# A change to a kernel

A Trainium2 kernel in Tile for eight cores. Each change is traced through the code before it is run; then its result is given, and at the end why.

## The inputs

From the reference program:

~~~python
kernel_name = 'mk_conv_attn_hybrid_d2_conv_nchw256_52d0c3'
~~~

The reference program's inputs, by name, type and shape, before any split over the cores:

~~~text
x: bfloat16 [1, 256, 48, 48]
L0_conv_Wq: bfloat16 [256, 256]
L0_conv_bq: bfloat16 [256]
L0_conv_Wk: bfloat16 [256, 256]
L0_conv_bk: bfloat16 [256]
L0_conv_Wv: bfloat16 [256, 256]
L0_conv_bv: bfloat16 [256]
L0_conv_Wo: bfloat16 [256, 256]
L0_conv_bo: bfloat16 [256]
L1_attn_W0: bfloat16 [256, 256]
L1_attn_b0: bfloat16 [256]
L1_attn_Ws: bfloat16 [256, 64]
L1_attn_bs: bfloat16 [64]
L1_attn_Wqkv: bfloat16 [256, 768]
L1_attn_bqkv: bfloat16 [768]
L1_attn_Wout: bfloat16 [256, 256]
L1_attn_bout: bfloat16 [256]
L1_ffn_Wg: bfloat16 [256, 8]
L1_ffn_bg: bfloat16 [8]
L1_ffn_W1: bfloat16 [8, 256, 1024]
L1_ffn_b1: bfloat16 [8, 1024]
L1_ffn_W2: bfloat16 [8, 1024, 256]
L1_ffn_b2: bfloat16 [8, 256]
~~~

## The kernel

This version passes the check below. Parts that the changes do not touch are left out, as marked.

~~~python
import concourse.bass as bass
import concourse.tile as tile
from concourse import mybir
from concourse.masks import make_identity
ACT = mybir.ActivationFunctionType
ALU = mybir.AluOpType
AX = mybir.AxisListType
F32 = mybir.dt.float32
BF = mybir.dt.bfloat16
I32 = mybir.dt.int32
U32 = mybir.dt.uint32
PSUM = bass.MemoryType.PSUM
GROUPS = [list(range(8))]
NPX = 2304
CAP = 128
LIMIT = 2.0 * (8.0 * 60.0) ** 2 / 1.05
T = 288
NQ = 1152
TT = 96
# ... lines 20 to 25 left out
def kernel(tc, ins, outs):
    nc = tc.nc
    X = ins["x"].rearrange("a c h w -> (a c) (h w)")
    OUT = outs[0].rearrange("a c h w -> (a c) (h w)")
    w = {k: ins[k][:] for k in ins}
    def vec(name):
        return w[name].rearrange("(a n) -> a n", a=1)
    with tc.tile_pool(name="const", bufs=1) as cp, tc.tile_pool(name="work", bufs=1) as wk, tc.tile_pool(name="psT", bufs=1, space=PSUM) as pt:
        def pj(shape, dt=F32):
            return pt.tile(shape, dt, name="pj", tag="pj")
# ... lines 36 to 40 left out
        nc.scalar.dma_start(out=rows_e[2:6, :].rearrange("p (d n) -> p d n", d=2), in_=w["L0_conv_bq"].rearrange("(a b n) -> a b n", b=1, n=64).broadcast_to([4, 2, 64]))
        bvb = cp.tile([128, 256], BF, name="bvb")
        nc.scalar.dma_start(out=bvb[:], in_=vec("L0_conv_bv").broadcast_to([128, 256]))
        nhalf = cp.tile([128, 3, 1], F32, name="nhalf")
        nc.vector.memset(nhalf[:], -0.5)
        xs = cp.tile([128, 2, NPX], BF, name="xs")
        for off, n, a in XCH:
            nc.sync.dma_start(out=xs[:, :, off:off + n], in_=X[:, off:off + n].rearrange("(k p) n -> p k n", p=128))
        wz = cp.tile([128, 512], BF, name="wz")
        nc.vector.memset(wz[:], 0.0)
        idb = cp.tile([128, 128], BF, name="idb")
        make_identity(nc, idb[:])
# ... lines 53 to 56 left out
        def load2(name, n, eng):
            t = cp.tile([128, 2, n], BF, name="ld_" + name)
            eng.dma_start(out=t[:], in_=w[name].rearrange("(k p) n -> p k n", p=128))
# ... lines 60 to 67 left out
        xc = cp.tile([128, 2, 2 * SH + T], BF, name="xc")
        nc.sync.dma_start(out=xc[:, :, 0:SH], in_=X[:, bass.ds(pid * SH + SH, SH)].rearrange("(k p) n -> p k n", p=128))
        nc.sync.dma_start(out=xc[:, :, 2 * SH:2 * SH + T], in_=X[:, bass.ds(pid * T, T)].rearrange("(k p) n -> p k n", p=128))
        nc.sync.dma_start(out=xc[:, :, SH:2 * SH], in_=X[:, 0:SH].rearrange("(k p) n -> p k n", p=128))
# ... lines 72 to 77 stand in the diff
        def vview(t, i):
            return t[:, i, 256:516].rearrange("p (h d) -> p h d", h=4)
        for t in (kvo, kvs):
            for i in range(2):
                nc.gpsimd.memset(vview(t, i)[:, :, 64:65], 1.0)
        wo_n = load2("L0_conv_Wo", 256, nc.sync)
        w0_n = load2("L1_attn_W0", 256, nc.sync)
# ... lines 85 to 87 left out
        wg_n = load2("L1_ffn_Wg", 8, nc.sync)
# ... lines 89 to 91 left out
        def loadrow(name, n):
            t = cp.tile([1, n], BF, name="row_" + name)
            nc.sync.dma_start(out=t[:], in_=vec(name))
            return t
        bo_r = loadrow("L0_conv_bo", 256)
# ... lines 97 to 103 stand in the diff
        w2 = cp.tile([128, 8, 8, 256], BF, name="w2")
        junk = wk.tile([128, 512], BF, name="junk")
        stc = wk.tile([128, 4], F32, name="stc")
        aacc = [wk.tile([128, 2], F32, name="aacc%d" % c) for c in range(len(XCH) - 1)] + [stc[:, 2:4]]
# ... lines 108 to 112 left out
        for c, (off, n, a) in enumerate(XCH):
            nc.scalar.activation(junk[:, 0:a], xs[:, 1, off:off + a], ACT.Copy, scale=1.0 / NPX, accum_out=aacc[c][:, 0:1])
            nc.scalar.activation(junk[:, 0:a], xs[:, 1, off:off + a], ACT.Square, scale=1.0 / 48.0, accum_out=aacc[c][:, 1:2])
            m = (n + 511) // 512
            for j in range(m):
                nc.vector.bn_stats(b0st[:, blk, :], xs[:, 0, off + j * (n // m):off + (j + 1) * (n // m)])
                blk += 1
            nc.vector.bn_stats(b1st[:, c, :], xs[:, 1, off + a:off + n])
        for d, b in ((stc, b0st), (st1, b1st)):
            nc.vector.bn_aggr(d[:, 0:2], b[:])
            nc.vector.scalar_tensor_tensor(d[:, 1:2], d[:, 0:1], d[:, 0:1], d[:, 1:2], ALU.mult, ALU.add)
        xn = cp.tile([128, 2, 2 * SH + T], BF, name="xn")
# ... lines 125 to 127 left out
        wkT = cp.tile([128, 2, 256], BF, name="wkT")
        wvT = cp.tile([128, 2, 256], BF, name="wvT")
        woT = cp.tile([128, 2, 256], BF, name="woT")
        w0T = cp.tile([128, 2, 256], BF, name="w0T")
# ... lines 132 to 138 stand in the diff
        bq2r = cp.tile([1, 768], BF, name="bq2r")
        woutm = cp.tile([128, 2, 4, 256], BF, name="woutm")
        mask4 = cp.tile([128, 4, 64], BF, name="mask4")
        osb = wk.tile([128, QT, 64], BF, name="osb")
        sel0 = cp.tile([8, 128], BF, name="sel0")
        iot = cp.tile([TT, 3, 8], F32, name="iot")
        cap = cp.tile([TT, CAP], BF, name="cap")
        ut = cp.tile([TT, TT], BF, name="ut")
        idw = cp.tile([TT, 3, TT + 8], BF, name="idw")
        idf = cp.tile([128, 128], F32, name="idf")
        with tc.tile_pool(name="psA", bufs=2, space=PSUM) as pa, tc.tile_pool(name="pexp", bufs=7) as pe:
            def big(shape=(128, 2, 512), dt=F32):
                return pa.tile(list(shape), dt, name="s", tag="s")
            def warm(n, ps, rhs):
                for _ in range(n):
                    nc.tensor.matmul(ps[:, 0, 0:rhs.shape[-1]], wz[:, 0:128], rhs, start=True, stop=True)
            def transpose_w(dst, src, eng, ps):
                for co in range(2):
                    for ci in range(2):
                        nc.tensor.transpose(ps[:, ci, co * 128:(co + 1) * 128], src[:, co, ci * 128:(ci + 1) * 128], idb[:])
                eng(dst[:], ps[:])
            op = pa.tile([128, 3, 512], F32, name="o", tag="o", bufs=1)
            wps = big()
            warm(13, wps, wz[:])
            warm(4, wps, xs[:, 0, XCH[2][0]:XCH[2][0] + 512])
            ps = pj([128, 6])
            nc.tensor.matmul(ps[:], rows_e[:], idb[:6, :6], start=True, stop=True)
# ... lines 166 to 168 left out
            for c in range(len(XCH) - 1):
                nc.tensor.matmul(gps[:, 2:4], gmf, aacc[c][:], start=c == 0, stop=False, skip_group_check=True)
            nc.tensor.matmul(gps, gmf, stc[:], start=False, stop=False, skip_group_check=True)
            nc.tensor.matmul(gps[:, 2:4], gmb[:], st1[:], start=False, stop=True, skip_group_check=True)
# ... lines 173 to 175 left out
            nc.vector.tensor_tensor(ve[:], gs[:, :, 0:1], gs[:, :, 0:1], ALU.mult)
            nc.vector.scalar_tensor_tensor(ve[:], gs[:, :, 1:2], 1e-5, ve[:], ALU.add, ALU.subtract)
# ... lines 178 to 219 left out
            with tc.collective(replica_groups=GROUPS, shared_outs=kvg, sems=2) as cc:
                incs = [cc.remote_dma_broadcast_einops(kvg[i], kvo[:, i, :], remote_sem=cc.sems[i], repeat="R p f -> S p R f") for i in range(2)]
                for i in range(2):
                    cc.wait_inc(cc.sems[i], incs[i], acquire=[kvg[i]])
# ... lines 224 to 263 left out
            work = {}
            def wo_T():
# ... lines 266 to 269 left out
                for co in range(2):
                    for m in range(2):
                        nc.tensor.transpose(ps[:, m, co * 128:(co + 1) * 128], wop[:, co, m * 128:(m + 1) * 128], idb[:])
                nc.vector.tensor_copy(woT[:], ps[:])
            ksq = xs[:].rearrange("p k n -> p (k n)").rearrange("p (i n) -> p i n", n=256)
# ... lines 275 to 279 left out
            def squares():
# ... lines 281 to 283 left out
                nc.gpsimd.tensor_tensor(qsq[:], qdf, qdf, ALU.mult)
                nc.gpsimd.tensor_tensor(ksq[:, 0:2], kvs[:, :, 0:256], kvs[:, :, 0:256], ALU.mult)
                for a in range(2):
                    nc.gpsimd.tensor_tensor(ksq[:, 2 + 8 * a:10 + 8 * a], kvg[a][:, :, 0:256], kvg[a][:, :, 0:256], ALU.mult)
            def norms(part):
                if part == 0:
                    nps.append(pj([128, 128]))
                    for t in range(QT):
                        nc.tensor.matmul(nps[0][:, 72 + t:73 + t], qsq[:, t * 128:(t + 1) * 128], ones[:, 0:1], start=True, stop=True)
# ... lines 293 to 295 left out
                if part == 2:
                    nc.vector.tensor_reduce(nrm[:, 0:1], nps[0][:, 0:72], AX.X, ALU.max)
                    nc.vector.tensor_reduce(nrm[:, 1:2], nps[0][:, 72:81], AX.X, ALU.max)
            def bound():
                ps = pj([1, 2, 128])
                for c in range(2):
                    nc.tensor.matmul(ps[:, c, :], nrm[:, c:c + 1], idf[:], start=True, stop=True)
                m2 = wk.tile([1, 2, 1], F32, name="m2")
                nc.vector.tensor_reduce(m2[:], ps[:], AX.X, ALU.max)
                pr = wk.tile([1, 1], F32, name="pr")
                nc.vector.tensor_tensor(pr[:], m2[:, 0, :], m2[:, 1, :], ALU.mult)
                nc.vector.tensor_single_scalar(flag[:], pr[:], LIMIT, ALU.is_le)
            def fold_s():
                ps = pj([128, 2, 64])
# ... lines 310 to 316 stand in the diff
                    nc.tensor.matmul(ps[:], b0c[:, k:k + 1], ws_n[:, k, :], start=k == 0, stop=k == 1)
                nc.vector.tensor_tensor(bws[:], ps[:], bs_r[:], ALU.add)
                ps = pj([TT, 64])
                nc.tensor.matmul(ps[:], ones[0:1, 0:TT], bws[:], start=True, stop=True)
                nc.vector.tensor_copy(bwsb[:], ps[:])
            def fold_qkv(c, m):
                ps = pj([128, 384])
                for k in range(2):
                    nc.tensor.matmul(ps[:], w0T[:, k, c * 128:(c + 1) * 128], wqkv_n[:, k, m * 384:(m + 1) * 384], start=k == 0, stop=k == 1)
                nc.vector.tensor_copy(wq2[:, c, m * 384:(m + 1) * 384], ps[:])
            def fold_bq(m):
                ps = pj([1, 384])
                for k in range(2):
                    nc.tensor.matmul(ps[:], b0c[:, k:k + 1], wqkv_n[:, k, m * 384:(m + 1) * 384], start=k == 0, stop=k == 1)
                nc.vector.tensor_tensor(bq2r[:, m * 384:(m + 1) * 384], ps[:], bqkv_r[:, m * 384:(m + 1) * 384], ALU.add)
            def late_cols():
                ps = pj([128, 66], BF)
                nc.tensor.transpose(ps[:], rows[:], idb[:66, :66])
                nc.vector.tensor_copy(cols[:], ps[:, 0:64])
                nc.vector.tensor_copy(b0c[:], ps[:, 64:66])
            def late_const():
                make_identity(nc, idf[:])
# ... lines 339 to 342 left out
                for b in range(4):
                    r = slice(b * 32, b * 32 + 32)
                    nc.gpsimd.tensor_copy(woutm[r, :, b, :], wout_n[r, :, :])
                nc.gpsimd.memset(sel0[:], 0.0)
                nc.gpsimd.memset(sel0[0:1, :], 1.0)
# ... lines 348 to 351 left out
                cap_i = cp.tile([TT, CAP], I32, name="cap_i")
                nc.gpsimd.iota(cap_i[:], pattern=[[1, CAP]], base=1, channel_multiplier=0)
                nc.gpsimd.tensor_copy(cap[:], cap_i[:])
                nc.gpsimd.memset(ut[:], 1.0)
                nc.gpsimd.affine_select(out=ut[:], in_=ut[:], compare_op=ALU.is_gt, fill=0.0, base=0, pattern=[[1, TT]], channel_multiplier=-1)
                for i in range(3):
                    nc.gpsimd.tensor_copy(idw[:, i, 0:TT], idb[0:TT, 0:TT])
            work[14] = [squares]
# ... lines 360 to 369 stand in the diff
                nc.scalar.activation(p[:], ss.pop(n)[:], ACT.Exp, scale=0.125)
                if n + 2 < NSLOT:
                    ss[n + 2] = scores(n + 2)
                pv(n, p)
                for f in work.get(n, ()):
                    f()
            safe = nc.values_load(flag[0:1, 0:1], min_val=0, max_val=1)
            with tc.If(safe < 1):
# ... lines 378 to 381 left out
                with tc.For_i(0, 18, 1) as t:
                    nc.vector.tensor_copy(kc[:], kva[:, bass.ds(t, 1), :])
                    for j in range(QT):
                        s = big()
                        for r in range(2):
                            h = slice(r * 64, r * 64 + 64)
                            nc.tensor.matmul(s[:, r, 0:256], qdf[h, j * 128:(j + 1) * 128], kc[h, 0, 0:256], start=True, stop=True)
                        nc.vector.tensor_reduce(mt[:, j, :], s[:, :, 0:256], AX.XY, ALU.max)
# ... lines 390 to 394 left out
                ps = pj([128, 128], BF)
                nc.tensor.transpose(ps[:], nm[:].rearrange("p a b -> p (a b)"), idb[:])
# ... lines 397 to 402 left out
                nc.vector.tensor_tensor(pick[:], pick[:], nmt[:].broadcast_to([128, QT, 128]), ALU.mult)
                pf = pick[:].rearrange("p t n -> p (t n)")
                nc.vector.memset(o[:], 0.0)
                with tc.For_i(0, 18, 1) as t:
                    nc.vector.tensor_copy(kc[:], kva[:, bass.ds(t, 1), :])
                    for co in range(2):
                        for c in (0, 4, 8):
                            m = min(4, QT - c)
                            q = slice(c * 128, (c + m) * 128)
                            s = big()
                            for r in range(2):
                                h = slice(r * 64, r * 64 + 64)
                                nc.tensor.matmul(s[:, r, 0:m * 128], kc[h, 0, co * 128:(co + 1) * 128], qdf[h, q], start=True, stop=False)
                                nc.tensor.matmul(s[:, r, 0:m * 128], ones[h, :], pf[h, q], start=False, stop=True)
                            p = pe.tile([128, 2, 512], BF, name="p")
                            nc.scalar.activation(p[:, :, 0:m * 128], s[:, :, 0:m * 128], ACT.Exp, scale=0.125)
                            for r in range(2):
                                v0 = 256 + (2 * co + r) * 65
                                for x in range(m):
                                    j = c + x
                                    b, y = (0, j) if j < 7 else (2, j - 7)
                                    nc.tensor.matmul(o[:, b, y * 65:y * 65 + 65], p[:, r, x * 128:(x + 1) * 128], kc[:, 0, v0:v0 + 65], start=False, stop=False, skip_group_check=True)
# ... lines 425 to 428 left out
            nc.scalar.copy(os_[:].rearrange(f), o[:, 1, 0:455])
            nc.vector.tensor_tensor(os_[:].rearrange(f), o[:, 0, 0:455], os_[:].rearrange(f), ALU.add)
            nc.vector.reciprocal(rd[:, 0:7], os_[:, :, 64:65])
# ... lines 432 to 498 stand in the diff
                sm = wk.tile([TT, 3, 1], F32, name="sm")
# ... lines 500 to 518 stand in the diff
                    nc.vector.scalar_tensor_tensor(smr[:, i, :], sm[:, i, :], -1.0, r1[:, i, :], ALU.mult, ALU.mult)
                    nc.vector.tensor_scalar(sw[:, i, :], se[:, i, :], sm[:, i, :], None, ALU.mult)
                    nc.vector.tensor_scalar(swr[:, i, :], se[:, i, :], smr[:, i, :], None, ALU.mult)
                    for c in (2, 0, 1):
                        lhsT = ones[0:TT, :] if c == 2 else x1[:, i, c * 128:(c + 1) * 128]
                        nc.tensor.matmul(zp[:, c, :], lhsT, (sw if c == 2 else swr)[:, i, :], start=i == 0 and c == 2, stop=i == 2 and c == 1, skip_group_check=True)
                zs = wk.tile([128, 192], BF, name="zs")
                vcopy(zs[:], zp[:].rearrange("p a b -> p (a b)"))
                zall = wk.tile([128, 8, 192], BF, name="zall")
                with tc.collective(replica_groups=GROUPS, shared_outs=[zall[:]], sems=1) as cc:
                    (recv,) = cc.sems
                    inc = cc.remote_dma_broadcast_einops(zall[:], zs[:], remote_sem=recv, repeat="R p f -> S p R f")
                    cc.wait_inc(recv, inc, acquire=[zall[:]])
                swT = wk.tile([64, T], BF, name="swT")
                ps = pm([64, T], BF)
# ... lines 534 to 540 stand in the diff
                for r in range(8):
                    nc.tensor.matmul(zsum[:].rearrange("p a b -> p (a b)"), idb[:], zall[:, r, 0:128], start=r == 0, stop=r == 7)
                den = wk.tile([128, 64], F32, name="den")
                nc.vector.tensor_scalar_add(den[:], dsum[:], 1e-9)
                db = wk.tile([1, 64], BF, name="db")
                scopy(db[:], dsum[0:1, :])
                zb = wk.tile([128, 2, 64], BF, name="zb")
                scopy(zb[:], zsum[:])
                rden = wk.tile([128, 1, 64], F32, name="rden")
# ... lines 550 to 564 stand in the diff
                sc = ph([128, 4, 64])
                for n in range(2):
                    nc.vector.tensor_tensor(qm[:, n], qps_[:, n:n + 1, :].broadcast_to([128, 4, 64]), mr[:], ALU.mult)
# ... lines 568 to 570 left out
                nc.vector.tensor_tensor(vT[:], vps[:], rden[:].broadcast_to([128, 2, 64]), ALU.mult)
                vw = wk.tile([128, 2, 2, 256], BF, name="vw")
                vwp = []
                for g in range(2):
                    ps = pm([128, 2, 256])
                    vwp.append(ps)
# ... lines 577 to 580 left out
                nc.vector.tensor_reduce(smx[:], sc[:], AX.X, ALU.max)
                sd = wk.tile([128, 4, 64], F32, name="sd")
                nc.vector.tensor_tensor(sd[:], sc[:], smx[:].broadcast_to([128, 4, 64]), ALU.subtract)
                scopy(vw[:, 0], vwp[0][:])
                nc.scalar.activation(sd[:], sd[:], ACT.Exp, scale=32.0 ** -0.5)
                scopy(vw[:, 1], vwp[1][:])
                nc.scalar.activation(dum[:, 1:2], sd[0:1, 0, 0:1], ACT.Gelu)
                sz = wk.tile([128, 4, 1], F32, name="sz")
                nc.vector.tensor_reduce(sz[:], sd[:], AX.X, ALU.add)
# ... lines 590 to 596 stand in the diff
                    nc.tensor.transpose(ps[:, g, :], sa[:, 2 * g:2 * g + 2, :].rearrange("p a b -> p (a b)"), idb[:])
                vcopy(aT[:], ps[:])
                mp = pm([64, 256])
                for g in range(2):
                    for n in range(2):
                        nc.tensor.matmul(mp[:], aT[:, g, n * 64:(n + 1) * 64], vw[:, g, n, :], start=g == 0 and n == 0, stop=g == 1 and n == 1)
                ms = wk.tile([64, 256], BF, name="ms")
# ... lines 604 to 637 stand in the diff
                for c in range(2):
                    nc.vector.tensor_tensor(m12[:, c], iot[:], i8f[:, :, c:c + 1].broadcast_to([TT, 3, 8]), ALU.is_equal)
                mask = wk.tile([TT, 3, 8], BF, name="mask")
# ... lines 641 to 648 stand in the diff
                    nc.tensor.matmul(rk[:, i, :], ut[:], mask[:, i, :], start=i == 0, stop=True)
                for i in range(3):
                    nc.tensor.matmul(rk[:, 3, :], ones[0:TT, 0:TT], mask[:, i, :], start=i == 0, stop=i == 2)
                s1 = wk.tile([TT, 3, 8], F32, name="s1")
                nc.vector.scalar_tensor_tensor(s1[:], rk[:, 0:3, :], 1.0, mask[:], ALU.add, ALU.mult)
# ... lines 654 to 755 stand in the diff
~~~

## The check

Each version is built for the chip and then run in the instruction-level simulator with its race detector on. The run must end, and the outputs must be finite and agree with the reference within bounds. A version can fail by a data race, a semaphore race, a deadlock, NaN or inf, wrong values, a read of memory that it has not written, or a refusal by the build. The simulator fills memory that was never written with NaN and refuses most reads of bytes that still belong to an earlier tile. Tile gives a tile its slot at its first write; tiles of one tag take their slots in the order in which the code first writes them, while other ready work may be reordered; a deadlock over slots is found when the kernel is built.

## Change 1, to the kernel above

~~~diff
--- before.py
+++ after.py
@@ -72,6 +72,8 @@
         xo = xc[:, :, 2 * SH:2 * SH + T]
         ones = cp.tile([128, 128], BF, name="ones")
         nc.gpsimd.memset(ones[:], 1.0)
+        one_r = cp.tile([1, T], BF, name="one_r")
+        nc.gpsimd.memset(one_r[:], 1.0)
         kvo = cp.tile([128, 2, 516], BF, name="kvo")
         kva = cp.tile([128, 18, 516], BF, name="kva")
         kvs, kvg = kva[:, 0:2], [kva[:, 2:10], kva[:, 10:18]]
@@ -97,7 +99,8 @@
         bout_r = loadrow("L1_attn_bout", 256)
         bs_r = loadrow("L1_attn_bs", 64)
         bqkv_r = loadrow("L1_attn_bqkv", 768)
-        bg_r = loadrow("L1_ffn_bg", 8)
+        bgb = cp.tile([TT, 8], BF, name="bgb")
+        nc.sync.dma_start(out=bgb[:], in_=vec("L1_ffn_bg").broadcast_to([TT, 8]))
         b2n = cp.tile([8, 256], BF, name="b2n")
         nc.sync.dma_start(out=b2n[:], in_=w["L1_ffn_b2"])
         w1 = cp.tile([128, 8, 2, 1024], BF, name="w1")
@@ -132,7 +135,9 @@
         cole = cp.tile([128, 6], F32, name="cole")
         cols = cp.tile([128, 64], F32, name="cols")
         b0c = cp.tile([128, 2], BF, name="b0c")
+        wsr = cp.tile([128, 2, 64], BF, name="wsr")
         wsf = cp.tile([128, 2, 64], BF, name="wsf")
+        wgf = cp.tile([128, 2, 8], BF, name="wgf")
         bws = cp.tile([1, 64], BF, name="bws")
         bwsb = cp.tile([TT, 64], F32, name="bwsb")
         wq2 = cp.tile([128, 2, 768], BF, name="wq2")
@@ -310,7 +315,12 @@
                 for c in range(2):
                     for k in range(2):
                         nc.tensor.matmul(ps[:, c, :], w0T[:, k, c * 128:(c + 1) * 128], ws_n[:, k, :], start=k == 0, stop=k == 1)
-                nc.vector.tensor_scalar_mul(wsf[:], ps[:], -1.0)
+                nc.vector.tensor_copy(wsr[:], ps[:])
+            def center(dst, src, n):
+                ps = pj([128, 1, n])
+                for k in range(2):
+                    nc.tensor.matmul(ps[:, 0, :], ones[:], src[:, k, :], start=k == 0, stop=k == 1)
+                nc.vector.scalar_tensor_tensor(dst[:], ps[:].broadcast_to([128, 2, n]), -1.0 / 256, src[:], ALU.mult, ALU.add)
             def fold_bs():
                 ps = pj([1, 64])
                 for k in range(2):
@@ -360,10 +370,10 @@
             for t in range(3):
                 work[32 + 2 * t] = [lambda t=t: norms(t)]
             work[40] = [bound]
-            late = [late_cols, late_const, wo_T, lambda: transpose_w(w0T, w0_n, nc.vector.tensor_copy, pj([128, 2, 256], BF)), fold_s, fold_bs]
+            late = [late_cols, late_const, wo_T, lambda: transpose_w(w0T, w0_n, nc.vector.tensor_copy, pj([128, 2, 256], BF)), fold_s, lambda: center(wsf, wsr, 64), fold_bs, lambda: center(wgf, wg_n, 8)]
             late += [lambda c=c, m=m: fold_qkv(c, m) for c in range(2) for m in range(2)] + [lambda: fold_bq(0), lambda: fold_bq(1)]
             for i, f in enumerate(late):
-                work.setdefault(12 + 5 * i, []).append(f)
+                work.setdefault(12 + 4 * i, []).append(f)
             ss = {0: scores(0), 1: scores(1)}
             for n in range(NSLOT):
                 p = pe.tile([128, 2, 512], BF, name="p")
@@ -432,67 +442,77 @@
             nc.vector.reciprocal(rd[:, 7:9], o2[:, :, 64:65])
             nc.vector.tensor_tensor(osb[:, 0:7], os_[:, :, 0:64], rd[:, 0:7].broadcast_to([128, 7, 64]), ALU.mult)
             nc.vector.tensor_tensor(osb[:, 7:9], o2[:, :, 0:64], rd[:, 7:9].broadcast_to([128, 2, 64]), ALU.mult)
-        with tc.tile_pool(name="psU", bufs=1, space=PSUM) as pu, tc.tile_pool(name="psB", bufs=2, space=PSUM) as pb, tc.tile_pool(name="ffn", bufs=2) as fp:
+        with tc.tile_pool(name="psB", bufs=2, space=PSUM) as pb, tc.tile_pool(name="psU", bufs=1, space=PSUM) as pu, tc.tile_pool(name="ffn", bufs=2) as fp:
             def pm(shape, dt=F32):
-                return pb.tile(shape, dt, name="m", tag="m", bufs=3)
-            def copy2(k, dst, src):
-                (nc.vector.tensor_copy, nc.scalar.copy)[k](dst, src)
+                return pb.tile(shape, dt, name="m", tag="m")
             def ph(shape, dt=F32):
-                return pb.tile(shape, dt, name="hp", tag="hp", bufs=3)
-            def warm2(n):
-                ps = ph([128, 256])
+                return pb.tile(shape, dt, name="hp", tag="hp")
+            def warm2(n, ps=None):
+                start = ps is None
+                if start:
+                    ps = ph([128, 256])[:]
                 for _ in range(n):
-                    nc.tensor.matmul(ps[:], wz[:, 0:128], wz[:, 0:256], start=True, stop=True)
-            tt = [pj([TT, 512]), pu.tile([TT, 512], F32, name="pu", tag="pu")]
+                    nc.tensor.matmul(ps, wz[:, 0:128], wz[:, 0:256], start=start, stop=True, skip_group_check=True)
+            pm([128, 512]), pm([128, 512]), ph([128, 512]), ph([128, 512])
+            tk = [pu.tile([128, 512], F32, name="tk%d" % i, tag="tk%d" % i) for i in range(2)]
+            accs = [pj([128, 512]), pu.tile([128, 512], F32, name="pu", tag="pu")]
             def ti(i):
-                return tt[i // 2][:, (i % 2) * 256:(i % 2) * 256 + 256]
+                return tk[i // 2][0:TT, (i % 2) * 256:(i % 2) * 256 + 256]
             def tok(i):
                 return slice(i * TT, (i + 1) * TT)
             def add_t(i, lhsT, rhs, stop=False):
                 nc.tensor.matmul(ti(i), lhsT, rhs, start=False, stop=stop, skip_group_check=True)
-            def stats(st, mv, r, each):
-                def eps_pow(t):
-                    nc.gpsimd.tensor_scalar_add(r[:, t], mv[:, t, 1:2], 1e-5)
-                    nc.gpsimd.tensor_tensor(r[:, t], r[:, t], nhalf[0:TT, t], ALU.pow)
+            def add_c(c, lhsT, rhs, start=False):
+                nc.tensor.matmul(accs[c][:, 0:T], lhsT, rhs, start=start, stop=False, skip_group_check=True)
+            def stats(st, mv, r):
+                def eps_pow(i):
+                    nc.gpsimd.tensor_scalar_add(r[:, i, :], mv[:, i, 1:2], 1e-5)
+                    nc.gpsimd.tensor_tensor(r[:, i, :], r[:, i, :], nhalf[0:TT, i, :], ALU.pow)
                 nc.vector.bn_stats(st[:, 0, :], ti(0))
                 nc.vector.bn_stats(st[:, 1, :], ti(1))
                 nc.vector.bn_aggr(mv[:, 0, :], st[:, 0, :])
-                if each:
-                    eps_pow(slice(0, 1))
+                eps_pow(0)
                 nc.vector.bn_stats(st[:, 2, :], ti(2))
                 nc.vector.bn_aggr(mv[:, 1, :], st[:, 1, :])
-                if each:
-                    eps_pow(slice(1, 2))
+                eps_pow(1)
                 nc.vector.bn_aggr(mv[:, 2, :], st[:, 2, :])
-                eps_pow(slice(2, 3) if each else slice(0, 3))
-            def turn(dst, src, eng, i):
-                ps = pm([128, 2, TT], BF)
+                eps_pow(2)
+            def turn(dst, src, eng, i, pool):
+                ps = pool([128, 2, TT], BF)
                 for k in range(2):
                     nc.tensor.transpose(ps[:, k, :], src[:, i, k * 128:(k + 1) * 128], idb[:TT, :TT])
-                eng(dst[:, :, tok(i)], ps[:])
+                return lambda: eng(dst[:, :, tok(i)], ps[:])
             vcopy, scopy = nc.vector.tensor_copy, nc.scalar.copy
-            order = tc.manual_schedule(engines={mybir.EngineType.PE, mybir.EngineType.Activation, mybir.EngineType.DVE})
-            with order:
+            engines = {mybir.EngineType.PE, mybir.EngineType.Activation, mybir.EngineType.DVE}
+            with tc.manual_schedule(engines=engines):
+                for i in range(3):
+                    for k in range(2):
+                        nc.tensor.matmul(ti(i)[:, k * 128:(k + 1) * 128], xo[:, k, tok(i)], idb[:], start=(i % 2 == 0 and k == 0), stop=False, skip_group_check=True)
+                    add_t(i, ones[0:1, 0:TT], bo_r[:])
+                for c in range(2):
+                    add_c(c, idb[:], xo[:, c, :], start=True)
+                    add_c(c, bo_r[:, c * 128:(c + 1) * 128], one_r[:])
+                warm2(5, tk[1][:, 256:512])
                 oT = wk.tile([128, 2, QT, 32], BF, name="oT")
                 for i in range(3):
-                    ps = pm([128, 3, 2, 32])
+                    ps = (pm, pm, ph)[i]([128, 3, 2, 32])
                     for t in range(3):
                         for a in range(2):
                             nc.tensor.matmul(ps[a * 64:(a + 1) * 64, t].rearrange("p m n -> p (m n)"), osb[:, 3 * i + t, :], idb[:, a * 64:(a + 1) * 64], start=True, stop=True)
                     (vcopy, scopy, vcopy)[i](oT[:, :, 3 * i:3 * i + 3, :].rearrange("p m t n -> p t m n"), ps[:])
-                for i in range(3):
-                    for k in range(2):
-                        nc.tensor.matmul(ti(i)[:, k * 128:(k + 1) * 128], xo[:, k, tok(i)], idb[:], start=(i % 2 == 0 and k == 0), stop=False, skip_group_check=True)
-                    add_t(i, ones[0:1, 0:TT], bo_r[:])
+                warm2(2)
                 for i in range(3):
                     for k in range(2):
                         add_t(i, oT[:, k, 3 * i:3 * i + 3, :].rearrange("p t n -> p (t n)"), woT[:, k, :])
+                for c in range(2):
+                    for k in range(2):
+                        add_c(c, woT[:, k, c * 128:(c + 1) * 128], oT[:, k].rearrange("p t n -> p (t n)"))
                 st1_ = wk.tile([TT, 3, 6], F32, name="ln1s")
                 mv1 = wk.tile([TT, 3, 2], F32, name="ln1m")
                 r1 = wk.tile([TT, 3, 1], F32, name="ln1r")
-                stats(st1_, mv1, r1, False)
+                stats(st1_, mv1, r1)
                 x1 = wk.tile([TT, 3, 256], BF, name="x1")
-                x1T = wk.tile([128, 2, T], BF, name="x1T")
+                tT = wk.tile([128, 2, T], BF, name="tT")
                 sl = wk.tile([TT, 3, 64], F32, name="sl")
                 mx = wk.tile([TT, 3, 1], F32, name="mx")
                 se = wk.tile([TT, 3, 64], BF, name="se")
@@ -500,19 +520,24 @@
                 smr = wk.tile([TT, 3, 1], F32, name="smr")
                 sw = wk.tile([TT, 3, 64], BF, name="sw")
                 swr = wk.tile([TT, 3, 64], BF, name="swr")
+                for c in range(2):
+                    scopy(tT[:, c, :], accs[c][:, 0:T])
+                warm2(6)
+                ps = ph([TT, 3, 64])
+                for i in range(3):
+                    for c in range(2):
+                        nc.tensor.matmul(ps[:, i, :], tT[:, c, tok(i)], wsf[:, c, :], start=c == 0, stop=c == 1)
                 for i in range(3):
                     nc.scalar.activation(x1[:, i, :], ti(i), ACT.Identity, bias=mv1[:, i, 0:1], scale=-1.0)
                 for i in range(3):
-                    turn(x1T, x1, (vcopy, scopy, vcopy)[i], i)
-                    ps = ph([TT, 64])
-                    for k in range(2):
-                        nc.tensor.matmul(ps[:], x1T[:, k, tok(i)], wsf[:, k, :], start=k == 0, stop=k == 1)
-                    nc.vector.scalar_tensor_tensor(sl[:, i, :], ps[:], r1[:, i, :], bwsb[:], ALU.mult, ALU.add)
+                    nc.vector.scalar_tensor_tensor(sl[:, i, :], ps[:, i, :], r1[:, i, :], bwsb[:], ALU.mult, ALU.add)
                     nc.vector.tensor_reduce(mx[:, i, :], sl[:, i, :], AX.X, ALU.max, negate=True)
                     nc.scalar.activation(se[:, i, :], sl[:, i, :], ACT.Exp, bias=mx[:, i, :], accum_out=sm[:, i, :])
                 for i in range(3):
                     add_t(i, ones[0:1, 0:TT], bout_r[:])
-                warm2(5)
+                for c in range(2):
+                    add_c(c, bout_r[:, c * 128:(c + 1) * 128], one_r[:])
+                warm2(8)
                 zp = pm([128, 3, 64])
                 for i in range(3):
                     nc.vector.reciprocal(sm[:, i, :], sm[:, i, :])
@@ -534,7 +559,7 @@
                 for i in range(3):
                     nc.tensor.transpose(ps[:, tok(i)], sw[:, i, :], idb[:TT, :TT])
                 scopy(swT[:], ps[:])
-                warm2(7)
+                warm2(14)
                 dsum, zsum = pm([128, 64]), pm([128, 2, 64])
                 for r in range(8):
                     nc.tensor.matmul(dsum[:], idb[:], zall[:, r, 128:192], start=r == 0, stop=r == 7)
@@ -550,15 +575,16 @@
                 nc.vector.reciprocal(rden[:, 0, :], den[:])
                 mr = wk.tile([128, 4, 64], F32, name="mr")
                 nc.vector.tensor_tensor(mr[:], mask4[:], rden[:].broadcast_to([128, 4, 64]), ALU.mult)
-                def qkv(j):
-                    ps = pm([128, 2, 64])
+                warm2(1)
+                def qkv(j, pool):
+                    ps = pool([128, 2, 64])
                     for n in range(2):
                         m = slice((2 * j + n) * 128, (2 * j + n + 1) * 128)
                         for k in range(2):
                             nc.tensor.matmul(ps[:, n, :], wq2[:, k, m], zb[:, k, :], start=k == 0, stop=False)
                         nc.tensor.matmul(ps[:, n, :], bq2r[:, m], db[:], start=False, stop=True)
                     return ps
-                kps, qps_, vps = qkv(1), qkv(0), qkv(2)
+                kps, qps_, vps = qkv(1, pm), qkv(0, ph), qkv(2, pm)
                 kT2 = wk.tile([128, 2, 64], BF, name="kT2")
                 nc.vector.tensor_tensor(kT2[:], kps[:], rden[:].broadcast_to([128, 2, 64]), ALU.mult)
                 qm = wk.tile([128, 2, 4, 64], BF, name="qm")
@@ -590,7 +616,7 @@
                 nc.vector.reciprocal(sz[:], sz[:])
                 sa = wk.tile([128, 4, 64], BF, name="sa")
                 nc.vector.tensor_tensor(sa[:], sd[:], sz[:].broadcast_to([128, 4, 64]), ALU.mult)
-                warm2(8)
+                warm2(10)
                 aT = wk.tile([128, 2, 128], BF, name="aT")
                 ps = pm([128, 2, 128], BF)
                 for g in range(2):
@@ -604,34 +630,40 @@
                 vcopy(ms[:], mp[:])
                 for i in range(3):
                     add_t(i, swT[:, tok(i)], ms[:], stop=i > 0)
-                warm2(9)
+                for c in range(2):
+                    add_c(c, ms[:, c * 128:(c + 1) * 128], swT[:])
                 st2_ = wk.tile([TT, 3, 6], F32, name="ln2s")
                 mv2 = wk.tile([TT, 3, 2], F32, name="ln2m")
                 r2 = wk.tile([TT, 3, 1], F32, name="ln2r")
-                stats(st2_, mv2, r2, True)
+                stats(st2_, mv2, r2)
+                for c in range(2):
+                    scopy(tT[:, c, :], accs[c][:, 0:T])
+                warm2(7)
+                lg = ph([TT, 3, 8])
+                for i in range(3):
+                    for c in range(2):
+                        nc.tensor.matmul(lg[:, i, :], tT[:, c, tok(i)], wgf[:, c, :], start=c == 0, stop=c == 1)
+                warm2(8)
                 x2 = wk.tile([TT, 3, 256], BF, name="x2")
-                nmr = wk.tile([TT, 1], F32, name="nmr")
                 x2T = wk.tile([128, 2, T], BF, name="x2T")
-                t1 = wk.tile([TT, 3, 256], F32, name="t1")
+                nmr = wk.tile([TT, 3, 1], F32, name="nmr")
                 nc.vector.tensor_scalar(x2[:, 0, :], ti(0), mv2[:, 0, 0:1], r2[:, 0, :], ALU.subtract, ALU.mult)
-                nc.vector.scalar_tensor_tensor(nmr[:], mv2[:, 1, 0:1], -1.0, r2[:, 1, :], ALU.mult, ALU.mult)
-                nc.scalar.activation(x2[:, 1, :], ti(1), ACT.Identity, bias=nmr[:], scale=r2[:, 1, :])
-                nc.vector.tensor_scalar(x2[:, 2, :], ti(2), mv2[:, 2, 0:1], r2[:, 2, :], ALU.subtract, ALU.mult)
-                lgp = []
+                for i in (1, 2):
+                    nc.vector.scalar_tensor_tensor(nmr[:, i, :], mv2[:, i, 0:1], -1.0, r2[:, i, :], ALU.mult, ALU.mult)
+                    nc.scalar.activation(x2[:, i, :], ti(i), ACT.Identity, bias=nmr[:, i, :], scale=r2[:, i, :])
+                evs = [turn(x2T, x2, scopy, i, (pm, ph, pm)[i]) for i in range(3)]
+                for f in evs:
+                    f()
+                warm2(2)
+                lgs = wk.tile([TT, 3, 8], F32, name="lgs")
                 t8 = wk.tile([TT, 3, 8], F32, name="t8")
                 i8 = wk.tile([TT, 3, 8], U32, name="i8")
                 for i in range(3):
-                    turn(x2T, x2, (vcopy, scopy, vcopy)[i], i)
-                    lg = ph([TT, 8])
-                    for k in range(2):
-                        nc.tensor.matmul(lg[:], x2T[:, k, tok(i)], wg_n[:, k, :], start=k == 0, stop=False)
-                    nc.tensor.matmul(lg[:], ones[0:1, 0:TT], bg_r[:], start=False, stop=True)
-                    lgp.append(lg)
-                for i in range(3):
-                    scopy(t1[:, i, :], ti(i))
-                for i in range(3):
-                    nc.vector.max(t8[:, i, :], lgp[i][:])
-                    nc.vector.max_index(i8[:, i, :], t8[:, i, :], lgp[i][:])
+                    nc.vector.scalar_tensor_tensor(lgs[:, i, :], lg[:, i, :], r2[:, i, :], bgb[:], ALU.mult, ALU.add)
+                for i in range(3):
+                    nc.vector.max(t8[:, i, :], lgs[:, i, :])
+                for i in range(3):
+                    nc.vector.max_index(i8[:, i, :], t8[:, i, :], lgs[:, i, :])
                 i8f = wk.tile([TT, 3, 2], F32, name="i8f")
                 vcopy(i8f[:], i8[:, :, 0:2])
                 m12 = wk.tile([TT, 2, 3, 8], F32, name="m12")
@@ -641,8 +673,28 @@
                 nc.vector.tensor_tensor(mask[:], m12[:, 0], m12[:, 1], ALU.add)
                 dlt = wk.tile([TT, 3, 1], F32, name="dlt")
                 nc.vector.tensor_tensor(dlt[:], t8[:, :, 0:1], t8[:, :, 1:2], ALU.subtract)
+                dm = wk.tile([TT, 3, 8], F32, name="dm")
+                nc.vector.tensor_tensor(dm[:], m12[:, 0], m12[:, 1], ALU.subtract)
+                up0 = {}
+                def dense_up(t):
+                    hp = cyc_h([128, T])
+                    for k in range(2):
+                        nc.tensor.matmul(hp[:], w1[:, 0, k, t * 128:(t + 1) * 128], x2T[:, k, :], start=k == 0, stop=k == 1)
+                    up0[t] = fp.tile([128, T], BF, name="hf", bufs=8)
+                    nc.scalar.activation(up0[t][:], hp[:], ACT.Gelu, bias=cols[:, t:t + 1])
+                turns = {"m": 0, "h": 0}
+                def cyc(tag, spare):
+                    def f(shape, dt=F32):
+                        turns[tag] += 1
+                        if turns[tag] % 3 == 0:
+                            return pu.tile(shape, dt, name=spare, tag=spare)
+                        return (pm if tag == "m" else ph)(shape, dt)
+                    return f
+                cyc_m, cyc_h = cyc("m", "tk0"), cyc("h", "tk1")
+                dense_up(0)
+                dense_up(1)
                 nc.scalar.activation(dlt[:], dlt[:], ACT.Tanh, scale=0.5)
-                rk = pm([TT, 4, 8])
+                rk = cyc_m([TT, 4, 8])
                 for i in range(3):
                     for j in range(i):
                         nc.tensor.matmul(rk[:, i, :], ones[0:TT, 0:TT], mask[:, j, :], start=j == 0, stop=False)
@@ -654,102 +706,116 @@
                 cm = wk.tile([1, 1], F32, name="cm")
                 nc.vector.tensor_reduce(cm[:], rk[0:1, 3, 1:8], AX.X, ALU.max)
                 fits = wk.tile([1, 1], I32, name="fits")
+                def perm(s1e, shift=0.0):
+                    pt_ = fp.tile([TT, 3, CAP], BF, name="perm", bufs=3)
+                    for i in range(3):
+                        if shift:
+                            nc.vector.tensor_scalar(pt_[:, i, :], cap[:], s1e[:, i, :], -shift, ALU.subtract, ALU.is_equal)
+                        else:
+                            nc.vector.tensor_scalar(pt_[:, i, :], cap[:], s1e[:, i, :], None, ALU.is_equal)
+                    return pt_
+                def pick_in(pt_, eng):
+                    ps = cyc_m([128, 2, CAP])
+                    for k in range(2):
+                        for i in range(3):
+                            nc.tensor.matmul(ps[:, k, :], x2[:, i, k * 128:(k + 1) * 128], pt_[:, i, :], start=i == 0, stop=i == 2)
+                    xg = fp.tile([128, 2, CAP], BF, name="xg")
+                    return xg, lambda: eng(xg[:], ps[:])
+                def spread_out(pt_, wcol):
+                    ps = cyc_m([128, 3, TT + 8])
+                    for i in range(3):
+                        nc.tensor.matmul(ps[:, i, :], pt_[:, i, :], idw[:, i, :], start=True, stop=True)
+                    g = fp.tile([128, 1], F32, name="g")
+                    nc.vector.tensor_reduce(g[:], ps[:, :, TT + wcol], AX.X, ALU.add)
+                    pw = fp.tile([128, 3, TT], BF, name="pw")
+                    nc.vector.tensor_scalar(pw[:], ps[:, :, 0:TT], g[:], None, ALU.mult)
+                    return pw
+                def expert_up(xg, w1e, bcol):
+                    hs = fp.tile([128, 8, CAP], BF, name="hs")
+                    for t in range(8):
+                        hp = cyc_h([128, CAP])
+                        for k in range(2):
+                            nc.tensor.matmul(hp[:], w1e[:, k, t * 128:(t + 1) * 128], xg[:, k, :], start=k == 0, stop=k == 1)
+                        nc.scalar.activation(hs[:, t, :], hp[:], ACT.Gelu, bias=bcol[:, t:t + 1])
+                    return hs
+                def expert_down(hs, pw, w2e):
+                    ps = cyc_m([128, 256])
+                    for t in range(8):
+                        nc.tensor.matmul(ps[:], hs[:, t, :], w2e[:, t, :], start=t == 0, stop=t == 7)
+                    y = fp.tile([128, 256], BF, name="y")
+                    vcopy(y[:], ps[:])
+                    for c in range(2):
+                        add_c(c, y[:, c * 128:(c + 1) * 128], pw[:].rearrange("p i n -> p (i n)"))
+                perms = {1: perm(s1[:, :, 1:2])}
+                for t in range(2, 6):
+                    dense_up(t)
+                g1 = wk.tile([TT, 3, 1], F32, name="g1")
+                nc.vector.tensor_scalar(g1[:], dlt[:], 0.5, 0.5, ALU.mult, ALU.add)
+                nc.vector.tensor_tensor(dm[:], dm[:], g1[:].broadcast_to([TT, 3, 8]), ALU.mult)
+                nc.vector.tensor_tensor(idw[:, :, TT:TT + 8], dm[:], m12[:, 1], ALU.add)
                 nc.vector.tensor_single_scalar(fits[:], cm[:], float(CAP), ALU.is_le)
-            accs = [pj([128, 512]), pu.tile([128, 512], F32, name="pu", tag="pu")]
-            perms = [None] * 8
-            def perm(e, s1e, shift=0.0):
-                pt_ = fp.tile([TT, 3, CAP], BF, name="perm")
-                for i in range(3):
-                    if shift:
-                        nc.vector.tensor_scalar(pt_[:, i, :], cap[:], s1e[:, i, :], -shift, ALU.subtract, ALU.is_equal)
-                    else:
-                        nc.vector.tensor_scalar(pt_[:, i, :], cap[:], s1e[:, i, :], None, ALU.is_equal)
-                return pt_
-            def pick_in(pt_, eng):
-                ps = pm([128, 2, CAP])
-                for k in range(2):
-                    for i in range(3):
-                        nc.tensor.matmul(ps[:, k, :], x2[:, i, k * 128:(k + 1) * 128], pt_[:, i, :], start=i == 0, stop=i == 2)
-                xg = fp.tile([128, 2, CAP], BF, name="xg")
-                eng(xg[:], ps[:])
-                return xg
-            def spread_out(pt_, wcol):
-                ps = pm([128, 3, TT + 8])
-                for i in range(3):
-                    nc.tensor.matmul(ps[:, i, :], pt_[:, i, :], idw[:, i, :], start=True, stop=True)
-                g = fp.tile([128, 1], F32, name="g")
-                nc.vector.tensor_reduce(g[:], ps[:, :, TT + wcol], AX.X, ALU.add)
-                pw = fp.tile([128, 3, TT], BF, name="pw")
-                nc.vector.tensor_scalar(pw[:], ps[:, :, 0:TT], g[:], None, ALU.mult)
-                return pw
-            def expert_up(xg, w1e, bcol):
-                hs = fp.tile([128, 8, CAP], BF, name="hs")
+                xg1, ev = pick_in(perms[1], vcopy)
+                ev()
+                xgs, pws = {1: xg1}, {}
+                wdp = cyc_m([8, T], BF)
+                for i in range(3):
+                    nc.tensor.transpose(wdp[:, tok(i)], idw[:, i, TT:TT + 8], idb[:TT, :TT])
+                wdT = wk.tile([8, T], BF, name="wdT")
+                vcopy(wdT[:], wdp[:])
+                for t in range(6, 8):
+                    dense_up(t)
+                ps = cyc_m([128, T])
+                nc.tensor.matmul(ps[:], sel0[:], wdT[:], start=True, stop=True)
+                wb = wk.tile([128, T], BF, name="wb")
+                vcopy(wb[:], ps[:])
+                hws = []
                 for t in range(8):
-                    hp = ph([128, CAP])
-                    for k in range(2):
-                        nc.tensor.matmul(hp[:], w1e[:, k, t * 128:(t + 1) * 128], xg[:, k, :], start=k == 0, stop=k == 1)
-                    nc.scalar.activation(hs[:, t, :], hp[:], ACT.Gelu, bias=bcol[:, t:t + 1])
-                return hs
-            def expert_down(hs, pw, w2e):
-                ps = pm([128, 256])
+                    hw = fp.tile([128, T], BF, name="hw", bufs=8)
+                    nc.vector.tensor_tensor(hw[:], up0[t][:], wb[:], ALU.mult)
+                    hws.append(hw)
+                    if t == 1:
+                        perms[2] = perm(s1[:, :, 2:3])
+                hss = {1: expert_up(xgs[1], w1[:, 1], cols[:, 8:16])}
+                for c in range(2):
+                    add_c(c, b2n[:, c * 128:(c + 1) * 128], wdT[:])
                 for t in range(8):
-                    nc.tensor.matmul(ps[:], hs[:, t, :], w2e[:, t, :], start=t == 0, stop=t == 7)
-                y = fp.tile([128, 256], BF, name="y")
-                vcopy(y[:], ps[:])
-                for c in range(2):
-                    nc.tensor.matmul(accs[c][:, 0:T], y[:, c * 128:(c + 1) * 128], pw[:].rearrange("p i n -> p (i n)"), start=False, stop=False, skip_group_check=True)
-            perms[1] = perm(1, s1[:, :, 1:2])
-            g1 = wk.tile([TT, 3, 1], F32, name="g1")
-            nc.vector.tensor_scalar(g1[:], dlt[:], 0.5, 0.5, ALU.mult, ALU.add)
-            dm = wk.tile([TT, 3, 8], F32, name="dm")
-            nc.vector.tensor_tensor(dm[:], m12[:, 0], m12[:, 1], ALU.subtract)
-            nc.vector.tensor_tensor(dm[:], dm[:], g1[:].broadcast_to([TT, 3, 8]), ALU.mult)
-            nc.vector.tensor_tensor(idw[:, :, TT:TT + 8], dm[:], m12[:, 1], ALU.add)
-            wdp = pm([8, T], BF)
-            for i in range(3):
-                nc.tensor.transpose(wdp[:, tok(i)], idw[:, i, TT:TT + 8], idb[:TT, :TT])
-            wdT = wk.tile([8, T], BF, name="wdT")
-            vcopy(wdT[:], wdp[:])
-            ps = pm([128, T])
-            nc.tensor.matmul(ps[:], sel0[:], wdT[:], start=True, stop=True)
-            wb = wk.tile([128, T], BF, name="wb")
-            vcopy(wb[:], ps[:])
-            xgs, pws = {1: pick_in(perms[1], scopy)}, {}
-            hws = []
-            for t in range(8):
-                hp = ph([128, T])
-                for k in range(2):
-                    nc.tensor.matmul(hp[:], w1[:, 0, k, t * 128:(t + 1) * 128], x2T[:, k, :], start=k == 0, stop=k == 1)
-                hf = fp.tile([128, T], BF, name="hf")
-                nc.scalar.activation(hf[:], hp[:], ACT.Gelu, bias=cols[:, t:t + 1])
-                hw = fp.tile([128, T], BF, name="hw", bufs=8)
-                nc.vector.tensor_tensor(hw[:], hf[:], wb[:], ALU.mult)
-                hws.append(hw)
-            perms[2] = perm(2, s1[:, :, 2:3])
-            hss = {1: expert_up(xgs[1], w1[:, 1], cols[:, 8:16])}
-            for c in range(2):
-                for i in range(3):
-                    nc.tensor.matmul(accs[c][:, tok(i)], t1[:, i, c * 128:(c + 1) * 128], idf[:TT, :TT], start=i == 0, stop=False, skip_group_check=True)
-                nc.tensor.matmul(accs[c][:, 0:T], b2n[:, c * 128:(c + 1) * 128], wdT[:], start=False, stop=False, skip_group_check=True)
-            for t in range(8):
-                for c in range(2):
-                    nc.tensor.matmul(accs[c][:, 0:T], w2[:, 0, t, c * 128:(c + 1) * 128], hws[t][:], start=False, stop=False, skip_group_check=True)
+                    for c in range(2):
+                        add_c(c, w2[:, 0, t, c * 128:(c + 1) * 128], hws[t][:])
             for e in range(1, 8):
                 if e < 7:
-                    xgs[e + 1] = pick_in(perms[e + 1], scopy if e % 2 else vcopy)
+                    xgs[e + 1], ev = pick_in(perms[e + 1], scopy if e % 2 else vcopy)
+                    ev()
                 if e < 6:
-                    perms[e + 2] = perm(e + 2, s1[:, :, e + 2:e + 3])
+                    perms[e + 2] = perm(s1[:, :, e + 2:e + 3])
                 pws[e] = spread_out(perms[e], e)
                 if e < 7:
                     hss[e + 1] = expert_up(xgs[e + 1], w1[:, e + 1], cols[:, 8 * e + 8:8 * e + 16])
                 expert_down(hss[e], pws[e], w2[:, e])
+            fit = nc.values_load(fits[0:1, 0:1], min_val=0, max_val=1)
+            with tc.If(fit < 1):
+                kf = kva[:].rearrange("p i n -> p (i n)")
+                w1e = kf[:, 0:2048].rearrange("p (a k n) -> p a k n", a=1, k=2)
+                w2e = kf[:, 2048:4096].rearrange("p (a t n) -> p a t n", a=1, t=8)
+                s1e = wk.tile([TT, 3, 1], F32, name="s1e")
+                b1e = wk.tile([128, 1, 8], F32, name="b1e")
+                with tc.For_i(1, 8, 1) as e:
+                    nc.gpsimd.tensor_copy(w1e, w1[:, bass.ds(e, 1)])
+                    nc.vector.tensor_copy(w2e, w2[:, bass.ds(e, 1)])
+                    nc.vector.tensor_copy(s1e[:], s1[:, :, bass.ds(e, 1)])
+                    nc.vector.tensor_copy(b1e[:], cols[:].rearrange("p (e t) -> p e t", t=8)[:, bass.ds(e, 1), :])
+                    nc.vector.tensor_copy(idw[:, :, TT:TT + 1], idw[:, :, TT:TT + 8][:, :, bass.ds(e, 1)])
+                    for p in range(1, (T + CAP - 1) // CAP):
+                        pt_ = perm(s1e, float(p * CAP))
+                        xg, ev = pick_in(pt_, vcopy)
+                        ev()
+                        expert_down(expert_up(xg, w1e[:, 0], b1e[:, 0]), spread_out(pt_, 0), w2e[:, 0])
             fo = wk.tile([128, 2, T], BF, name="fo")
             vcopy(fo[:, 0, :], accs[0][:, 0:T])
             scopy(fo[:, 1, :], accs[1][:, 0:T])
-            fall = xs[:].rearrange("p k n -> p (k n)").rearrange("p (r c n) -> p r c n", r=8, c=2)
-            with tc.collective(replica_groups=GROUPS, shared_outs=[fall], sems=1) as cc:
-                (recv,) = cc.sems
-                inc = cc.remote_dma_broadcast_einops(fall.rearrange("p r c n -> p r (c n)"), fo[:].rearrange("p c n -> p (c n)"), remote_sem=recv, repeat="R p f -> S p R f")
-                cc.wait_inc(recv, inc, acquire=[fall])
+            fall = xs[:].rearrange("p k n -> p (k n)").rearrange("p (c r n) -> p c r n", r=8, c=2)
+            with tc.collective(replica_groups=GROUPS, shared_outs=[fall[:, 0], fall[:, 1]], sems=2) as cc:
+                incs = [cc.remote_dma_broadcast_einops(fall[:, c], fo[:, c, :], remote_sem=cc.sems[c], repeat="R p f -> S p R f") for c in range(2)]
+                for c in range(2):
+                    cc.wait_inc(cc.sems[c], incs[c], acquire=[fall[:, c]])
             for c in range(2):
-                (nc.sync, nc.scalar)[c].dma_start(out=OUT[c * 128:(c + 1) * 128, :].rearrange("p (r n) -> p r n", r=8), in_=fall[:, :, c, :])
+                (nc.sync, nc.scalar)[c].dma_start(out=OUT[c * 128:(c + 1) * 128, :].rearrange("p (r n) -> p r n", r=8), in_=fall[:, c])
~~~

### Trace

1. The hunks in order.
 - New `one_r` [1,288], filled by a gpsimd memset.
 - `bg_r` becomes `bgb` [96,8], loaded by a broadcast DMA.
 - New `wsr` and `wgf`.
 - `fold_s` now writes `wsr` without the sign, and the new `center` uses tag `pj`.
 - `late` grows to 14 entries with spacing 4.
 - Tail pools: `m` and `hp` with 2 slots each, then `tk0`, `tk1`, `pu`; `pj` becomes `accs[0]`.
 - `accs` accumulate the transposed residual from the start, which replaces `t1`; `tT` replaces `x1T`.
 - Slot logits and gate logits come from raw `tT` with centred weights.
 - `cyc_m` and `cyc_h` borrow `tk0` and `tk1`.
 - The expert code moves, and a fallback `tc.If(fit < 1)` appears.
 - The final collective is split in two over `fall` "p c r n".

2. New constants. `one_r` is written by memset. `bgb` is written by `nc.sync.dma_start` from a [1,8] row broadcast to [96,8], the same pattern as `bvb`. `wgf` and `wsf` are written by `center`. Every name has a writer before its first read.

3. Is `center` right? The matmul of `ones` with `src[:, k, :]`, k = 0 and 1, gives the sum over 256 rows on every partition. The vector line forms src − sum/256, with one PSUM input and one SBUF input, which is legal. Then x·(w − mean w) equals (x − mean x)·w. Multiplying by `r1` and adding `bwsb` gives the old logits. The old form had `x1` = mean − x times −w, so dropping `-1.0` matches. `x1` keeps its sign for `smr`. This closes.

4. Late work: do `pj` slots cycle? Slots are 12, 16, 20, 24, 28 (`fold_s`), 32 (`center`), 36 (`fold_bs`), 40 (`center(wgf)`), then up to 64, where the last was 67. `nps[0]` is born in `norms(0)` at 32 and last read at 36. `center` at 32 must wait for it, but `norms(1)` and `norms(2)` need nothing from `center`, and outside a manual schedule they may go ahead of it. The former spacing put `fold_s` at 32 in the same position. `w0T` (24) precedes `fold_s` (28), which precedes `center` (32). No cycle.

5. Banks in the tail: `m` 2 + `hp` 2 + `tk0` + `tk1` + `pu` = 7, plus `pj` 1 = 8. Each tile is at most 2 KiB. The four bare `pm`/`ph` calls are never written, so they take no slot.

6. Written bits. `ti(0)` with k=0 starts `tk0`; `ti(1)` finds clear bits and overwrites. `ti(2)` starts `tk1` on partitions 0–95. `accs[c]` starts with `add_c(c, idb[:], xo[:, c, :], start=True)` on all 128 partitions; every later write has start=False. The contents are x, bo, o·Wo, bout and `ms`, the same sum that `t1` carried, then b2 and the experts.

7. `warm2(5, tk[1][:, 256:512])` writes zeros with start=False on 128 partitions. Does it harm `ti(2)`? Its columns 256–511 are disjoint from 0–255. On partitions 96–127 `tk1` was never started, so by the Trainium skill's PSUM page a set bit left by an earlier user makes the matmul add onto old data. Does any line read those bytes? `ti` takes only `[0:TT, ...]`, columns 0–255 for i=2, and the later `tk1` tiles from `cyc_h` begin with start=True. No value flows out. Whether the simulator counts that addition as a read of an earlier tile's bytes is not settled by the printed lines, so a residual risk stays here.

8. Manual order with two slots.
 - `oT`: m1, m2, h1, each copied at once. Warm h2, h3; slot logits h4, read by DVE. Warm h5.
 - `zp` m3, `swT` m4, warm h6, `dsum` m5, `zsum` m6. `kps` m7 waits for `den` and `db`, `vps` m8 for `zb`; all three come earlier in program order. `qps_` is h8 and `sc` h9.
 - `vwp` m9 and m10 wait for `kT2` and `vT`, both on DVE and earlier. Aggregate `aT` m11 and `mp` m12 wait for the two `vw` copies, earlier on ACT.
 - `lg` h12, warm h13, turns m13, h14, m14. `lg` is read by DVE only after the turns. Could h14 block? h13 is released by its own matmuls, and the DVE read of `lg` depends on `lg`, `r2` and `bgb`, not on the turns, whose copies are on ACT. No cycle.

9. `cyc`. First trips: `dense_up(0)` and `dense_up(1)` use `hp`; the third takes `tk1`, whose last reader is the `x2` activation for i=2, earlier on ACT. For `m`: `rk`, `xg1`, then `wdp` takes `tk0`, last read by `x2` for i=0 and 1. A middle trip, e=3, has pick, spread and down, each emptied before its slot returns. Last trip, e=7: only spread and down. `perm` has 3 slots for e, e+1, e+2; `hf` has 8 for 8 live tiles.

10. Gate: `lgs` = `lg`·`r2` + `bgb`, read by `max` and `max_index` from SBUF. The bf16 rounding of `tT` is of the same order as that of the former bf16 `x2T`.

11. Fallback shapes: `kf` has 9288 elements, of which 4096 are used. `w1[:, bass.ds(e, 1)]` is [128,1,2,1024], matching `w1e`; `w2e` is [128,1,8,256]. The shift test is (cap − s1) = −128p for p = 1, 2. `idw` column `TT` is overwritten only after all static uses.

12. Final exchange: `fall[:, c]` is [128,8,288] and `fo[:, c, :]` is [128,288], the same form as `kvg[i]` with `kvo[:, i, :]`. Each half has its own semaphore, and each is waited for with its own `incs[c]` and acquire. The store reads [128,8,288] per c. No semaphore is shared.

13. SBUF growth: `hf` +3456 B, `perm` +768, `one_r` +576, `wsr` +256, against `t1` −3072; about 2 KiB net, which is small.

14. Forecast: no slot cycle, unordered access or wrong sum was found. The riskiest new access is the zero warm-up into partitions 96–127 of `tk1`; `return tk[i // 2][0:TT, ...]` keeps it from every reader. A pass is expected, with a refused read of stale bytes as the main alternative.

Verdict before the run: it passes the check (chance of passing: 69 in 100).

### Result

The version read memory that it had not written, or went out of bounds.

~~~text
concourse.bass_interp.WorkerFailure: Worker process crashed during simulation: 1 (exit code 1), 2 (exit code 1), 3 (exit code 1), 4 (exit code 1), 5 (exit code 1), 6 (exit code 1), 7 (exit code 1), 8 (exit code 1)
Worker 1 raised RuntimeError: Attempt to read data for psum tensor tk1_2344 (id: 127) accessed memory that's potentially conflicting with
- s_2074 (line 156, id: 108)
(The other workers' errors are in this exception's `raised`, and on stderr.)
~~~

## Trying a fix

Step 7 found it: the message's tk1_2344 is the tile behind `warm2(5, tk[1][:, 256:512])`, and s_2074 (line 156) is the earlier score tile whose bytes its partitions 96–127 still hold. The warm-up must stay on `0:TT`, with a stationary operand equally wide.

~~~diff
--- before.py
+++ after.py
@@ -453,5 +453,5 @@
                     ps = ph([128, 256])[:]
                 for _ in range(n):
-                    nc.tensor.matmul(ps, wz[:, 0:128], wz[:, 0:256], start=start, stop=True, skip_group_check=True)
+                    nc.tensor.matmul(ps, wz[:, 0:ps.shape[0]], wz[:, 0:256], start=start, stop=True, skip_group_check=True)
             pm([128, 512]), pm([128, 512]), ph([128, 512]), ph([128, 512])
             tk = [pu.tile([128, 512], F32, name="tk%d" % i, tag="tk%d" % i) for i in range(2)]
@@ -493,5 +493,5 @@
                     add_c(c, idb[:], xo[:, c, :], start=True)
                     add_c(c, bo_r[:, c * 128:(c + 1) * 128], one_r[:])
-                warm2(5, tk[1][:, 256:512])
+                warm2(5, tk[1][0:TT, 256:512])
                 oT = wk.tile([128, 2, QT, 32], BF, name="oT")
                 for i in range(3):
~~~

`ti(2)` starts the bank on partitions 0–95, so the narrowed warm-up finds clear bits in columns 256–511, writes zeros there and then adds zeros to them. No access remains on unstarted partitions. `ps.shape[0]` is 128 for the ordinary warm-ups, which stay as they were, and no slot or space total changes. The remaining risk is a race or a wrong value later in the tail, which this early stop may have hidden. Chance of passing: 84 in 100.

The patched version passed the check.

The run confirms that with the warm-up on `0:TT` no stale bytes are read and the whole check passes; it was not run on a chip. The patch cures the fault and gives up only the idle width, 96 stationary columns instead of 128. "must stay on `0:TT`" is too strong: a prior starting write over partitions 96–127 of the bank would also do, if it comes before `ti(2)` starts or stays in that quadrant, so that it does not clear the bits of `ti(2)`. "the earlier score tile" is a guess: line 156 lies in `big`, which also makes `wps`.

## Why change 1 failed

By the Trainium skill's PSUM page, the start flag clears only the quadrants written, and a matmul without it adds where the bit is set; adding reads the old word. Before the change, `warm2` took its own `ph` tile with `start=True`, so nothing was added. On a chip the addition would touch stale data, but no printed line reads it before a later start, so the outputs would not be harmed; not run.

The trace in hindsight. Step 7 reached the spot: it said that a set bit "makes the matmul add onto old data". It then asked only "Does any line read those bytes?" and left open whether the addition counts as a read. The check's own text says that most reads of an earlier tile's bytes are refused, and an accumulating matmul must read what it adds to, which was enough to forecast the refusal as likely. Step 14 let the lack of a later reader decide for a pass, though it kept a refused read of stale bytes as the main alternative.

Step 8's count of the `hp` tiles holds: three warm-ups that it does not name, `warm2(1)`, `warm2(10)` and `warm2(7)`, are h7, h10 and h11, so `qps_` is h8 and `lg` is h12. Each warm-up tile is released by its own matmuls, so its no-cycle finding stands, as the patched version bears out.

To carry over. When a matmul with `start=False` is added, compare its partitions with the 32-partition quadrants that a starting matmul of the same tile has written; the start clears the bits of every column of the bank there, and of no other quadrant. In any uncovered quadrant whose bits are still set, and whose bytes the tile itself has not written, it reads the bytes of the bank's former owner, even if nobody uses the sum.
